# A change to a kernel

A Trainium2 kernel in raw Bass. Each change is traced through the code before it is run; then its result is given, and at the end why.

## The inputs

From the reference program:

~~~python
kernel_name = 'mk_perceiver_d1_seqx_r2_65d08a'
~~~

The reference program's inputs, by name, type and shape:

~~~text
x: float32 [16, 64, 512]
ctx_1024: float32 [16, 1601, 512]
L0_xattn_Wq: float32 [512, 512]
L0_xattn_bq: float32 [512]
L0_xattn_Wk: float32 [512, 512]
L0_xattn_bk: float32 [512]
L0_xattn_Wv: float32 [512, 512]
L0_xattn_bv: float32 [512]
L0_attn_Wq: float32 [64, 512]
L0_attn_Wk: float32 [64, 512]
L0_attn_Wphi: float32 [64]
L0_attn_Wy_w: float32 [512, 512]
L0_attn_Wy_b: float32 [512]
L0_attn_We_w: float32 [512, 64]
L0_attn_We_b: float32 [512]
L0_ffn_gate_weight: float32 [8, 512]
L0_ffn_e_score_correction_bias: float32 [8]
L0_ffn_gate_proj: float32 [8, 256, 512]
L0_ffn_up_proj: float32 [8, 256, 512]
L0_ffn_down_proj: float32 [8, 512, 256]
~~~

## The kernel

This version passes the check below. Parts that the changes do not touch are left out, as marked.

~~~python
from contextlib import ExitStack
import concourse.bass as bass
from concourse import mybir
F32 = mybir.dt.float32
F32R = mybir.dt.float32r
I32 = mybir.dt.int32
ALU = mybir.AluOpType
ACT = mybir.ActivationFunctionType
AX = mybir.AxisListType
ds = bass.ds
LN_EPS = 1e-5
EPS_RHO = 1e-8
# ... lines 13 to 15 left out
P = 128
def perceiver_kernel(nc, x, ctx, ctx_t, wq, bq, wk, bk, wv_t, bv, wqk_t, wphi, wy_t, wy_b, we_t, we_b,
                     gate_t, gate_bias, gu_t, down_t, out):
    B, SQ, D = x.shape
    SK = ctx.shape[1]
    A = wphi.shape[0]
    E, _, I2 = gu_t.shape
    I = I2 // 2
    KD = D // P
    NP = B * SQ // P
    BP = P // SQ
# ... lines 27 to 31 left out
    RING = 10
    NC8 = SQ * SQ // 512
    LOW = 8
    POOL_CONSTS = 14
    GATE_CONSTS = POOL_CONSTS + 5
# ... lines 37 to 39 left out
    STRIP = P // 4
# ... lines 41 to 54 left out
    assert (B, SQ, D, A, NT, I) == (16, 64, 512, 64, 13, 256) and BP == 2
    def width(c):
        return min(CW, SK - c * CW)
    x_pairs = x.rearrange("(p b) s d -> p (b s) d", b=BP)
# ... lines 59 to 63 left out
    with ExitStack() as stack:
        base = (nc.sbuf_base + 63) // 64 * 64
        cursor = [base]
        def place(name, shape, dt=F32, at=None):
            n = 4
            for s in shape[1:]:
                n *= s
            where = cursor[0] if at is None else at
            if at is None:
                cursor[0] += (n + 31) // 32 * 32
            return nc.alloc_sbuf_tensor_at(name, shape, dt, offset=where)
# ... lines 75 to 78 left out
        CHUNK = BP * KD * CW * 4
        at_keys = region(NCH * CHUNK)
        keys = place("keys", [P, NCH, BP * KD, CW], at=at_keys)
# ... lines 82 to 92 left out
                        ("single", NP * E), ("wanted", len(LOADS) * 2)):
            plan[name] = place(name, [P, n], at=at_plan[0])
            at_plan[0] += (n * 4 + 31) // 32 * 32
        assert at_plan[0] <= at_keys + 24576
        at_plan[0] = at_keys + 40960 + 4 * 2048
        for name, n in (("pos", (NP + 1) * E), ("half_at", 24), ("chunk_at", E + 1), ("dump_at", 2 * NTILE),
                        ("token_id0", 2 * NP), ("token_id1", 2 * NP), ("parts", 2 * E), ("base", 2 * E), ("past", E),
                        ("whole", 1), ("room", 1), ("fit", E), ("used_whole", E), ("used_half", E), ("used", E), ("after", E),
                        ("top", E), ("step", E), ("shift", E), ("slot", 2 * NP), ("slot_i", 2 * NP), ("within", 2 * NP),
                        ("start_of", 2 * NP), ("value", 2 * NP), ("expert_f", 16), ("expert_n", 16)):
            plan[name] = place(name, [P, n], I32 if name in ("slot_i", "within", "expert_n") else F32, at=at_plan[0])
            at_plan[0] += (n * 4 + 31) // 32 * 32
        assert at_plan[0] <= at_keys + NCH * CHUNK
        x1t_lo2 = place("x1t_lo2", [P, KD, 512], F32R, at=at_keys + (NCH - 1) * CHUNK)
        at_vals = region(BP * RING * D * 4)
# ... lines 108 to 115 stand in the diff
        dn_raw[3] = place("dn_raw3", [P, I // P, D], at=at_vals + 28672)
        dn_raw.append(place("dn_raw5", [P, I // P, D], at=at_vals + 36864))
        at_proj = region(4 * KD * D * 4)
        wv_hi = place("wv_hi", [P, KD, D], F32R, at=at_proj)
        wv_lo = place("wv_lo", [P, KD, D], F32R, at=at_proj + 8192)
        wv_raw = place("wv_raw", [P, KD, D], F32, at=at_proj + 8192)
        wy_hi = place("wy_hi", [P, KD, D], F32R, at=at_proj + 16384)
        wy_lo = place("wy_lo", [P, KD, D], F32R, at=at_proj + 24576)
        wy_raw = place("wy_raw", [P, KD, D], F32, at=at_proj + 24576)
        dn_raw.append(place("dn_raw6", [P, I // P, D], at=at_proj + 4096))
        gu_raw += [place(f"gu_raw{j}", [P, KD, I2], at=at_proj + 8192 * (j - 4)) for j in (5, 6, 7)]
        xt_f = [place("xt_f0", [P, KD, P], at=at_vals + 32768), place("xt_f1", [P, KD, P], at=at_proj)]
        at_plane = region(SQ * SQ * 4)
        plane = place("plane", [P, SQ * SQ], at=at_plane)
        assert at_plane == at_proj + 32768
        got = place("got", [P, 2, NP, D], at=at_proj + 16384)
        gu_hi = [place(f"gu_hi{j}", [P, KD, I2], F32R, at=at_plane + 8192 * j) for j in range(2)]
        gu_lo = [place(f"gu_lo{j}", [P, KD, I2], F32R, at=at) for j, at in enumerate(
                 [at_keys, at_keys + 8192, at_vals, at_vals + 8192, at_vals + 16384] + [at_proj + 8192 * j for j in (1, 2, 3)])]
        xt_hi = [place("xt_hi0", [P, KD, P], F32R, at=at_vals + 32768), place("xt_hi1", [P, KD, P], F32R, at=at_proj)]
        x3t_late = [place(f"x3t{j}", [P, KD, P], at=at_plane + 2048 * (j - 6)) for j in (6, 7)]
        vals_first = place("vals_first", [P, NT - RING, BP, D], at=at_plane)
# ... lines 138 to 174 left out
        small = {"score": place("score", [P, NP * E])}
        small.update(early)
        small.update(plan)
# ... lines 178 to 184 left out
        bv_b = place("bv_b", [P, D])
        bwe_b = place("bwe_b", [P, D])
        we2 = place("we2", [P, D])
        wqk_sb = place("wqk_sb", [P, KD, P])
# ... lines 189 to 204 left out
        tmp = place("tmp", [P, D])
        x3t = [place(f"x3t{j}", [P, KD, P], at=at) for j, at in enumerate((at_norm, at_vy, at_tmp))]
        x3t += [x3t_probs] + x3t_mid + x3t_late
        small["masked0"] = place("masked0", [P, 4 * E])
        for name, n in (("ones", 2), ("bq_c", KD), ("bk_c", KD), ("kbias", KD), ("cq", NP), ("c0", 1), ("phi_c", 1),
# ... lines 210 to 213 left out
            small[name] = place(name, [P, n])
        small["gbias"] = place("gbias", [P, E])
        small["before"] = place("before", [P, E * E])
        small["expert_no"] = place("expert_no", [P, E])
        small["picked"] = place("picked", [P, (NP + 1) * E])
        lower = place("lower", [P, P])
        ones_sq = place("ones_sq", [P, P])
        gate_sb = place("gate_sb", [P, KD, E])
# ... lines 222 to 228 left out
        for name, n in (("choice1", 2 * E), ("grp1", E), ("grank1", E), ("gmask1", E), ("kept1", 2 * E), ("rank1", 2 * E),
                        ("index1", 2 * E), ("higher1", 2), ("s12", 2 * NP), ("wsum", NP), ("winv", NP),
                        ("score_m", 2 * NP * E)):
            small[name] = place(name, [P, n], at=at_late[0])
# ... lines 233 to 235 left out
        ps = stack.enter_context(nc.psum_tensor("ps", [P, 8, 512], F32))
        TRA, TRB, OUT, ACC = 4, 5, 6, 7
        def sem(name):
            return stack.enter_context(nc.semaphore(name))
        x_all_in, bias_in = sem("x_all_in"), sem("bias_in")
        wqk_in = [sem(f"wqk_in{k}") for k in range(KD)]
        x_all_in2 = sem("x_all_in2")
        proj_in, small_in = sem("proj_in"), sem("small_in")
        keys_in = [sem(f"keys_in{c}") for c in range(NCH)]
        vals_in = [sem(f"vals_in{g}") for g in range(len(GROUPS))]
        x_in_sem = sem("x_in_sem")
        gu_in = [sem(f"gu_in{j}") for j in range(NGU)]
        dn_in = [sem(f"dn_in{j}") for j in range(NDN)]
        xg_in = [sem(f"xg_in{j}") for j in range(4)]
        n3_out = sem("n3_out")
        o_out = [sem(f"o_out{j}") for j in range(2)]
        got_in = [sem(f"got_in{c}") for c in range(4)]
        plan_const, ids_mm, ids_ok, one_hot_ok, grid_ok, xt_f_ok = (sem("plan_const"), sem("ids_mm"), sem("ids_ok"),
# ... lines 254 to 262 stand in the diff
            sem("ln1_stat"), sem("ln1_sd"), sem("ln1_rs"), sem("ln1_ok"), sem("ln1_tr"), sem("ln1_hi"),
            sem("turned_lo"), sem("cq_ok"))
        q_mm, q_ok = sem("q_mm"), sem("q_ok")
        wsplit_hi, wsplit_lo = sem("wsplit_hi"), sem("wsplit_lo")
        q_ready, x_added, scored, max_step, ebias_ok, exp_done = (sem("q_ready"), sem("x_added"), sem("scored"),
                                                                   sem("max_step"), sem("ebias_ok"), sem("exp_done"))
        probs_tr, pt_act, pt_dve, pv_done, rinv_step, attended_ok = (sem("probs_tr"), sem("pt_act"), sem("pt_dve"),
                                                                     sem("pv_done"), sem("rinv_step"),
                                                                     sem("attended_ok"))
        o_tr, o_hi, o_lo, vproj, x1_ok, ln2_stat, ln2_sd, ln2_rs, ln2_ok = (
            sem("o_tr"), sem("o_hi"), sem("o_lo"), sem("vproj"), sem("x1_ok"), sem("ln2_stat"), sem("ln2_sd"),
            sem("ln2_rs"), sem("ln2_ok"))
        n_tr, n_f, n_hi, n_lo, qk_mm, qk_ok, vy_mm, vy_ok = (sem("n_tr"), sem("n_f"), sem("n_hi"), sem("n_lo"),
                                                             sem("qk_mm"), sem("qk_ok"), sem("vy_mm"), sem("vy_ok"))
        relu_act = sem("relu_act")
# ... lines 278 to 296 left out
        LOGIT_BANK = (OUT, GU, TRB)
# ... lines 298 to 300 left out
        X3_BANK = [ACC, TRB, ACC, TRA, GU, XT, ACC, TRA]
        LATE_SPREAD = [TRA, ACC, OUT, TRB]
# ... lines 303 to 318 left out
        SUM_BANK = [TRA, OUT, TRB, GU, ACC, XT, HT, O]
        SUM_ORDER = [0, 2, 1, 3, 4, 5, 6, 7]
        DVE_PICKS, POOL_PICKS, PE_PICKS = (0, 2, 3), (1, 4), (5, 6, 7)
        def diagonal(t, w):
            at = (2 * PE_PICKS.index(t) + w) * P
            return vy[:, at:at + P] if at < D else tmp[:, at - D:at - D + P]
# ... lines 325 to 339 left out
        def _(sp):
            half = NP // 2
            x_rows = x_pairs.rearrange("n p d -> p n d")
            for k in range(KD):
                sp.dma_start(wq_sb[:, k, :], wq[k * P:(k + 1) * P, :]).then_inc(wqk_in[k], 16)
            sp.dma_start(rows3[:, 0:half, :], x_rows[:, 0:half, :]).then_inc(x_all_in, 16)
            sp.dma_start(rows3[:, half:, :], x_rows[:, half:, :]).then_inc(x_all_in2, 16)
            def load_keys(p, c):
                if not (isinstance(p, int) and p == 0):
                    sp.wait_ge(scored, p * NCH - NCH + c + 1)
                sp.dma_start(keys[:, c, :, 0:width(c)],
                             ctx_t_rows[:, ds(p * (BP * KD), BP * KD), c * CW:c * CW + width(c)]
                             ).then_inc(keys_in[c], 16)
            def load_vals(p, g):
# ... lines 354 to 357 left out
                if g == 3 and not first:
                    sp.wait_ge(pv_done, p * 4 + 1)
                elif not first:
                    sp.wait_ge(pv_done, p * 4)
                for b in range(BP):
                    full = hi - lo if hi < NT else hi - lo - 1
                    start = (p * BP + b) * SK
                    sp.dma_start(into[:, slot:slot + full, b, :],
                                 ctx_flat[ds(start + lo * P, full * P), :].rearrange("(n p) d -> p n d", p=P)
                                 ).then_inc(vals_in[g], 16)
                    if hi == NT:
                        sp.dma_start(into[0:TAIL, slot + full, b, :],
                                     ctx_flat[ds(start + (NT - 1) * P, TAIL), :]).then_inc(vals_in[g], 16)
            def load_x(p):
                if not (isinstance(p, int) and p == 0):
                    sp.wait_ge(x1_ok, p)
# ... lines 374 to 379 stand in the diff
            sp.wait_ge(vrep_mm, 1)
            sp.wait_ge(bias_mm, 2)
            load_vals(0, 0)
            load_vals(0, 1)
            sp.wait_ge(cq_ok, NP)
            load_vals(0, 2)
            sp.wait_ge(q_mm, 2 * KD)
            load_keys(0, 3)
            load_x(0)
            load_vals(0, 3)
            def pair_loads(p, before):
                load_keys(p, 0)
                if before is not None:
                    load_vals(before, 3)
                load_keys(p, 1)
# ... lines 395 to 400 left out
            with sp.Fori(2, NP - 1) as p:
                pair_loads(p, p - 1)
            def store_n3(t):
                sp.wait_ge(ln3_ok, t + 1)
                sp.dma_start(n3d[t * P:(t + 1) * P, :], rows3[:, t, :]).then_inc(n3_out, 16)
            def expert_of(i):
                return sp.value_load(expert_i[0:1, i:i + 1], min_val=0, max_val=E - 1)
            def load_gu(n, e):
                if n >= NGU:
                    sp.wait_ge(gu_mm, LOADS[n - NGU] + 1)
                elif n >= 6:
                    sp.wait_ge(vy_mm, NP)
                elif n == 5:
                    sp.wait_ge(vproj, NP)
                elif n >= 2:
                    sp.wait_ge(pv_done, NP * 4)
                sp.dma_start(gu_raw[n % NGU][:], gu_t[ds(e, 1)].rearrange("e (p k) n -> p (e k) n", p=P)
                             ).then_inc(gu_in[n % NGU], 16)
            def load_dn(n, e):
                if n >= NDN:
                    sp.wait_ge(down_mm, LOADS[n - NDN] + 1)
                elif n == 6:
                    sp.wait_ge(vproj, NP)
                elif n in (1, 3, 5):
                    sp.wait_ge(pv_done, NP * 4)
                sp.dma_start(dn_raw[n % NDN][:], down_t[ds(e, 1)].rearrange("e (p k) n -> p (e k) n", p=P)
                             ).then_inc(dn_in[n % NDN], 16)
            def stored(i):
                for j in range(2):
                    sp.wait_ge(o_out[j], 16 * ((i - j) // 2 + 1))
            def load_picks(t):
                arrived = got_in[t] if t < 4 else keys_in[t - 4]
                sp.dma_start(got[:, :, t, :], ys[0:DUMP, :].rearrange("(w t p) d -> t p w d", w=2, p=P)[t]).then_inc(arrived, 16)
            def store_rows(t):
                sp.wait_ge(y_ok, SUM_ORDER.index(t) + 1)
                sp.dma_start(out_rows[t], rows3[:, t, :]).then_inc(out_done, 16)
# ... lines 437 to 447 left out
            sp.wait_ge(scored, NP * NCH)
            sp.wait_ge(expert_ok, 1)
# ... lines 450 to 462 left out
            sp.wait_ge(expert_ok, 2)
# ... lines 464 to 470 left out
            sp.wait_ge(zeros_out, 32)
# ... lines 472 to 475 left out
            sp.wait_ge(out_done, NP * 16)
        @block.gpsimd
        def _(pool):
            pool.memset(ident[:], 0.0).then_inc(pool_const, 1)
            pool.memset(sel_f[:], 0.0).then_inc(pool_const, 1)
            pool.memset(ex_t[:], 0.0).then_inc(pool_const, 1)
            pool.memset(ew_t[:], 0.0).then_inc(pool_const, 1)
            pool.memset(phi_sel[:], 0.0).then_inc(pool_const, 1)
            pool.memset(small["before"][:], 1.0).then_inc(pool_const, 1)
            pool.memset(small["low_rows"][:], 0.0).then_inc(pool_const, 1)
            pool.wait_ge(pool_const, 7)
            pool.affine_select(out=ident[:], in_=ident[:], compare_op=ALU.not_equal, fill=1.0, base=0,
                               pattern=[[-1, P]], channel_multiplier=1).then_inc(pool_const, 1)
            bf = small["before"][:, :].rearrange("p (e f) -> p e f", e=E)
            pool.affine_select(out=bf, in_=bf, compare_op=ALU.is_gt, fill=0.0, base=0,
                               pattern=[[1, E], [-1, E]], channel_multiplier=0).then_inc(pool_const, 1)
            for low in range(2):
                if low:
                    pool.wait_ge(pool_const, 11)
                for b in range(BP):
                    v = sel_f[:, :, b * A:(b + 1) * A].rearrange("p (g j) a -> p g j a", j=4)
                    pool.affine_select(out=v, in_=v, compare_op=ALU.not_equal, fill=1.0, base=-b - LOW * low,
                                       pattern=[[-2, 2], [-32, 4], [0, A]], channel_multiplier=1
                                       ).then_inc(pool_const, 1)
            v = small["low_rows"][:, :].rearrange("p (j r) -> p j r", j=4)
            pool.affine_select(out=v, in_=v, compare_op=ALU.not_equal, fill=-1.0, base=-LOW,
                               pattern=[[-32, 4], [-1, 4]], channel_multiplier=1).then_inc(pool_const, 1)
            pool.memset(lower[:], 1.0).then_inc(pool_const, 1)
            pool.memset(ones_sq[:], 1.0).then_inc(pool_const, 1)
            pool.memset(small["picked"][:], 0.0).then_inc(pool_const, 1)
            pool.iota(small["expert_no"][:], [[1, E]], base=0, channel_multiplier=0,
                      allow_small_or_imprecise_dtypes=True).then_inc(pool_const, 1)
            pool.wait_ge(pool_const, POOL_CONSTS + 4)
            pool.affine_select(out=lower[:], in_=lower[:], compare_op=ALU.is_gt, fill=0.0, base=0,
                               pattern=[[1, P]], channel_multiplier=-1).then_inc(pool_const, 1)
            def pair_inputs(p):
# ... lines 512 to 515 left out
                pool.tensor_tensor(x_in[:], x_in[:], bv_b[:], ALU.add).then_inc(x_added, 1)
            pool.wait_ge(x_all_in, 16)
            pool.wait_ge(q_ok, KD)
            pool.wait_ge(small_in, 16 * 10)
# ... lines 520 to 524 left out
            pool.iota(small["iota_p"][:], [[1, HALF]], base=0, channel_multiplier=0,
                      allow_small_or_imprecise_dtypes=True).then_inc(plan_const, 1)
            pool.iota(small["half_at"][:], [[HALF, 24]], base=0, channel_multiplier=0,
                      allow_small_or_imprecise_dtypes=True).then_inc(plan_const, 1)
            pool.iota(small["chunk_at"][:], [[P, E + 1]], base=0, channel_multiplier=0,
                      allow_small_or_imprecise_dtypes=True).then_inc(plan_const, 1)
            pool.iota(small["dump_at"][:], [[HALF, 2 * NTILE]], base=DUMP, channel_multiplier=1,
                      allow_small_or_imprecise_dtypes=True).then_inc(plan_const, 1)
            for g in range(2):
                pool.iota(small[f"token_id{g}"][:], [[NP * P, 2], [P, NP]], base=-DUMP - P * STAGE[g][0], channel_multiplier=1,
                          allow_small_or_imprecise_dtypes=True).then_inc(plan_const, 1)
            wanted = small["wanted"][:, :].rearrange("p (n s) -> p n s", s=2)
# ... lines 537 to 583 left out
                    pool.wait_ge(plan_const, 16)
                    pool.indirect_dma_start(ys, bass.IndirectOffsetOnAxis(ap=row_i[:, n:n + 1], axis=0), zeros[:], None
                                            ).then_inc(zeros_out, 16)
            pool.wait_ge(restored, NP)
            for n, t in enumerate(POOL_PICKS):
                r = rows3[:, t, :]
                for w in range(2):
                    pool.wait_ge(picks_scaled, 2 * n + w + 1)
                    if w:
                        pool.wait_ge(x_added, NP + 2 * n + 1)
                    pool.tensor_tensor(r, r, got[:, w, t, :], ALU.add).then_inc(x_added, 1)
        @block.scalar
        def _(act):
            for k in range(KD):
                act.dma_start(wk_sb[:, k, :], wk[k * P:(k + 1) * P, :]).then_inc(wqk_in[k], 16)
# ... lines 599 to 614 stand in the diff
                at = slice(4 * h, 4 * h + 4)
                act.wait_ge(ln1_stat, 4 * h + 4)
                root_of_var(small["sd1"][:, at], small["mv1"][:, :].rearrange("p (n t) -> p n t", t=2)[:, at, 1], ln1_sd)
            def high_m(m):
                act.wait_ge(m_mm, m + 1)
                act.copy(m_hi[:, m, :], ps[:, m, :]).then_inc(m_hi_ok, 1)
            def high_x1(t):
                act.wait_ge(ln1_tr, t + 1)
                act.copy((x1t_hi if t < 4 else x1t_hi2)[:, :, (t % 4) * P:(t % 4 + 1) * P],
                         ps[:, OUT + t % 2, :].rearrange("p (k n) -> p k n", k=KD)).then_inc(ln1_hi, 1)
            root1(0)
            high_m(0)
            high_m(1)
            high_x1(0)
# ... lines 629 to 636 stand in the diff
            act.copy(wy_hi[:], wy_raw[:]).then_inc(wsplit_hi, 1)
            act.wait_ge(pool_const, POOL_CONSTS)
            act.copy(sel[:], sel_f[:]).then_inc(sel_ok, 1)
            def exp_scores(p):
                if not (isinstance(p, int) and p == 0):
                    act.wait_ge(probs_tr, p * 4)
                    act.wait_ge(rinv_step, p * 2)
                act.wait_ge(ebias_ok, p + 1)
                for c in range(NCH):
                    act.activation(probs[:, c * CW:c * CW + width(c)], ps[:, c, 0:width(c)], ACT.Exp,
                                   bias=small["ebias"][:, 0:1], accum_out=small["sums"][:, c:c + 1]
                                   ).then_inc(exp_done, 1)
            def copy_norm_t(p):
                act.wait_ge(n_tr, p + 1)
                v = ps[:, TRA, :].rearrange("p (k n) -> p k n", k=KD)
# ... lines 652 to 656 left out
            def copy_probs_t(p, groups=(1, 3)):
                for g in groups:
# ... lines 659 to 661 left out
                    ins = act.copy(probs_t[:, lo:lo + full, :],
                                   ps[:, TRB, 0:full * P].rearrange("p (k n) -> p k n", n=P))
                    if hi == NT:
                        ins = act.copy(probs_t[0:TAIL, NT - 1, :], ps[0:TAIL, TRB, full * P:(full + 1) * P])
                    ins.then_inc(pt_act, 1)
            def root_half(p, h):
# ... lines 668 to 672 left out
                act.activation(v, v, ACT.Sqrt, bias=small["eps_rho"][:, 0:1]).then_inc(root_ok, 1)
# ... lines 674 to 677 left out
            def copy_o_t(p):
                act.wait_ge(o_tr, p + 1)
                act.copy(nt_hi[:], ps[:, TRA, :].rearrange("p (k n) -> p k n", k=KD)).then_inc(o_hi, 1)
# ... lines 681 to 685 left out
            def root2(p):
                act.wait_ge(ln2_stat, p * 2 + 2)
                root_of_var(small["sd2"][:], small["mv2"][:, 1:2], ln2_sd)
            def root3(lo, hi):
                act.wait_ge(ln3_stat, hi)
                root_of_var(small["sd3"][:, lo:hi],
                            small["mv3"][:, :].rearrange("p (n t) -> p n t", t=2)[:, lo:hi, 1], ln3_sd)
# ... lines 693 to 699 left out
            def gate_score(g):
                lo, hi = SETS[g]
                act.wait_ge(logit_mm, hi)
                act.activation(small["score"][:, lo * E:hi * E], ps[:, LOGIT_BANK[g], 0:(hi - lo) * E], ACT.Sigmoid
# ... lines 704 to 829 left out
                    copy_x(i + 1)
                if 8 < i < NTILE - 1:
                    evict_o(i - 1)
                copy_ht(i)
                if i + 2 in PARTED:
                    high_gu(i + 2)
            act.wait_ge(w12_ok, 1)
            for t in POOL_PICKS:
                wait_picks(act, t)
                for w in range(2):
                    act.activation(got[:, w, t, :], got[:, w, t, :], ACT.Copy, scale=w12[:, w * NP + t:w * NP + t + 1]
                                   ).then_inc(picks_scaled, 1)
        @block.vector
        def _(dve):
            sm = small
# ... lines 845 to 858 stand in the diff
                    dve.bn_stats(sm["st1"][:, 6 * t:6 * t + 6], rows3[:, t, :]).then_inc(ln1_rs, 1)
                for t in range(4 * h, 4 * h + 4):
                    dve.wait_ge(ln1_rs, t + 1 + h)
                    dve.bn_aggr(sm["mv1"][:, 2 * t:2 * t + 2], sm["st1"][:, 6 * t:6 * t + 6]).then_inc(ln1_stat, 1)
            def apply1(h):
                at = slice(4 * h, 4 * h + 4)
                dve.wait_ge(ln1_sd, h + 1)
                dve.reciprocal(sm["rs1"][:, at], sm["sd1"][:, at]).then_inc(ln1_rs, 1)
                dve.wait_ge(ln1_rs, 5 * h + 5)
                for t in range(4 * h, 4 * h + 4):
                    dve.tensor_scalar(rows3[:, t, :], rows3[:, t, :], sm["mv1"][:, 2 * t:2 * t + 1],
                                      sm["rs1"][:, t:t + 1], ALU.subtract, ALU.mult).then_inc(ln1_ok, 1)
            def low_m(m):
                dve.wait_ge(m_hi_ok, m + 1)
                dve.tensor_tensor(m_lo[:, m, :], ps[:, m, :], m_hi[:, m, :].bitcast(F32), ALU.subtract
                                  ).then_inc(m_lo_ok, 1)
            def low_x1(t):
                at = slice((t % 4) * P, (t % 4 + 1) * P)
                hi, lo = (x1t_hi, x1t_lo) if t < 4 else (x1t_hi2, x1t_lo2)
                dve.wait_ge(ln1_hi, t + 1)
                dve.tensor_tensor(lo[:, :, at], ps[:, OUT + t % 2, :].rearrange("p (k n) -> p k n", k=KD),
# ... lines 880 to 900 stand in the diff
            dve.wait_ge(bias_ok, 3)
            for t in range(NP):
                dve.tensor_tensor_reduce(out=ex[:], in0=rows3[:, t, :],
                                         in1=v_rep[:], scale=1.0, scalar=0.0, op0=ALU.mult, op1=ALU.add,
                                         accum_out=sm["cq"][:, t:t + 1]).then_inc(cq_ok, 1)
                dve.wait_ge(cq_ok, t + 1)
            dve.tensor_scalar(sm["cq"][:], sm["cq"][:], sm["c0"][:, 0:1], None, ALU.add).then_inc(cq_ok, 1)
            for h in range(2):
                for m in range(KD):
                    dve.wait_ge(q_mm, h * KD + m + 1)
                    dve.tensor_scalar(rows3[:, 4 * h:4 * h + 4, m * P:(m + 1) * P],
                                      ps[:, 4 * h + m, :].rearrange("p (t n) -> p t n", t=4), sm["kbias"][:, m:m + 1], None,
                                      ALU.add).then_inc(q_ok, 1)
            dve.wait_ge(wsplit_hi, 1)
            dve.tensor_tensor(wv_lo[:], wv_raw[:], wv_hi[:].bitcast(F32), ALU.subtract).then_inc(wsplit_lo, 1)
            dve.wait_ge(wsplit_hi, 2)
            dve.tensor_tensor(wy_lo[:], wy_raw[:], wy_hi[:].bitcast(F32), ALU.subtract).then_inc(wsplit_lo, 1)
            dve.wait_ge(small_in, 16 * 10)
            dve.wait_ge(pool_const, POOL_CONSTS)
            dve.reduce_sum(sm["minus_low"][:], sm["low_rows"][:], AX.X).then_inc(vec_const, 1)
            for b in range(BP):
                for g in range(2):
                    for at in (g * 2 + b, LOW + g * 2 + b):
                        dve.tensor_copy(phi_sel[b * A:(b + 1) * A, g, at:at + 1], sm["phi_c"][b * A:(b + 1) * A, :]
                                        ).then_inc(phi_ok, 1)
            dve.tensor_tensor(bwe_b[:], bwe_b[:], tmp[:], ALU.add).then_inc(bwe_ok, 1)
            dve.wait_ge(cq_ok, NP + 1)
            dve.wait_ge(vec_const, 6)
            def chunk_max(p, c):
                dve.wait_ge(scored, p * NCH + c + 1)
                dve.reduce_max(sm["mx"][:, c:c + 1], ps[:, c, 0:width(c)], AX.X).then_inc(max_step, 1)
            def row_max(p):
                dve.wait_ge(max_step, p * 6 + 4)
                dve.reduce_max(sm["mx1"][:], sm["mx"][:], AX.X).then_inc(max_step, 1)
# ... lines 935 to 941 left out
            def denominators(p):
                dve.wait_ge(den_mm, p + 1)
                dve.tensor_copy(sm["den"][:], ps[:, TRB, 0:1]).then_inc(den_ok, 1)
# ... lines 945 to 948 left out
            def finish_pair(p):
                dve.wait_ge(part_mm, p + 1)
                dve.scalar_tensor_tensor(out=tmp[:], in0=bwe_b[:], scalar=sm["den"][:, 0:1], in1=ps[:, OUT, :],
# ... lines 952 to 954 left out
                dve.scalar_tensor_tensor(out=row(p), in0=tmp[:], scalar=sm["rden"][:, 0:1], in1=row(p),
# ... lines 956 to 959 left out
            def low_norm_t(p):
                dve.wait_ge(n_hi, p + 1)
                dve.tensor_tensor(nt_lo[:], ps[:, TRA, :].rearrange("p (k n) -> p k n", k=KD),
                                  nt_hi[:].bitcast(F32), ALU.subtract).then_inc(n_lo, 1)
            def copy_qk(p):
# ... lines 965 to 967 left out
                for b in range(BP):
                    dve.tensor_copy(q2[b * A:(b + 1) * A, :], ps[0:A, TRB, b * SQ:(b + 1) * SQ])
                    ins = dve.tensor_copy(k2[b * A:(b + 1) * A, :], ps[A:2 * A, TRB, b * SQ:(b + 1) * SQ])
# ... lines 971 to 990 left out
            def copy_probs_t(p, groups):
                for g in groups:
                    lo, hi = GROUPS[g]
                    dve.wait_ge(probs_tr, p * 4 + g + 1)
                    dve.tensor_copy(probs_t[:, lo:hi, :],
                                    ps[:, TRA, 0:(hi - lo) * P].rearrange("p (k n) -> p k n", n=P)).then_inc(pt_dve, 1)
            def normalise(p):
                dve.wait_ge(exp_done, p * NCH + NCH)
                dve.reduce_sum(sm["ssum"][:], sm["sums"][:], AX.X).then_inc(rinv_step, 1)
# ... lines 1000 to 1004 left out
            def low_o_t(p):
                dve.wait_ge(o_hi, p + 1)
                dve.tensor_tensor(nt_lo[:], ps[:, TRA, :].rearrange("p (k n) -> p k n", k=KD),
                                  nt_hi[:].bitcast(F32), ALU.subtract).then_inc(o_lo, 1)
            def pairwise_softmax(p):
                dve.wait_ge(s16_mm, p + 1)
                v = ps[:, TRB, :].rearrange("p (i j) -> p i j", j=SQ)
                dve.reduce_max(sm["mx16"][:], v, AX.X).then_inc(s16_max, 1)
# ... lines 1013 to 1036 left out
            def gather_ex_t(p):
                dve.wait_ge(ex_tr, p + 1)
                for b in range(BP):
                    for par in range(2):
                        dst = ex_t[b * SQ:(b + 1) * SQ, b * SQ:(b + 1) * SQ].rearrange(
                            "p (g j m s) -> p g j m s", g=2, j=4, m=4)[:, :, :, :, par]
                        src = ps[par * SQ:(par + 1) * SQ, TRB, :].rearrange(
# ... lines 1044 to 1052 left out
            def sum_products(p, half):
                dve.wait_ge(prod, p * NC8 + (half + 1) * NC8 // 2)
                h = SQ // 2
                dve.reduce_sum(ew[:, half * h:(half + 1) * h],
                               plane[:, half * h * SQ:(half + 1) * h * SQ].rearrange("p (i j) -> p i j", j=SQ),
                               AX.X).then_inc(ew_red, 1)
            def place_sums(p):
                dve.wait_ge(ew_red, p * 2 + 2)
                for b in range(BP):
                    ins = dve.tensor_copy(ew_t[b * A:(b + 1) * A, b * SQ:(b + 1) * SQ], ew[b * A:(b + 1) * A, :])
# ... lines 1063 to 1087 left out
            def beaten(g, out_name, in_name, n):
# ... lines 1089 to 1098 left out
                link(dve.reduce_sum(sm[out_name][:, 0:T * n].rearrange("p (t e) -> p t e", e=n),
                                    beat[:, 0:T, 0:n, 0:n], AX.X))
            def pick_groups(g):
# ... lines 1102 to 1110 left out
                dve.wait_ge(pool_const, GATE_CONSTS)
                link(dve.tensor_tensor(sm[f"choice{s}"][:, 0:n].rearrange("p (t e) -> p t e", e=E), score,
                                       sm["gbias"][:, :].unsqueeze(1).to_broadcast([P, T, E]), ALU.add))
# ... lines 1114 to 1128 left out
            def mark_higher(g):
# ... lines 1130 to 1138 left out
                link(dve.reduce_max(sm[f"higher{s}"][:, 0:T], index, AX.X))
# ... lines 1140 to 1145 left out
            def bases():
# ... lines 1147 to 1151 left out
                link(dve.reduce_sum(sm["base"][:, :].rearrange("p (s e) -> p s e", s=2), sums, AX.X))
# ... lines 1153 to 1157 left out
                dve.tensor_tensor(sm["after"][:], sm["base"][:, 0:E], sm["parts"][:, 0:E], ALU.add)
# ... lines 1159 to 1169 left out
            def experts(g):
# ... lines 1171 to 1179 left out
                link(dve.reduce_sum(sm["expert_f"][:, 0:m], sm["started"][:, 0:m * 2 * E].rearrange("p (n s) -> p n s", s=2 * E),
                                    AX.X))
# ... lines 1182 to 1185 left out
            def mark_rows(g):
# ... lines 1187 to 1190 left out
                link(dve.reduce_sum(by_token(g, "slot"), slot_m, AX.X))
# ... lines 1192 to 1213 left out
            def measure_full():
# ... lines 1215 to 1225 left out
                link(dve.reduce_sum(whole, over, AX.X))
# ... lines 1227 to 1259 left out
            def plan_rest():
# ... lines 1261 to 1271 left out
                link(dve.reduce_sum(whole, over, AX.X))
# ... lines 1273 to 1287 left out
            def weigh():
# ... lines 1289 to 1292 left out
                link(dve.reduce_sum(sm["s12"][:], sm["score_m"][:, :].rearrange("p (w e) -> p w e", e=E), AX.X))
# ... lines 1294 to 1331 left out
            def take_row_weights():
                dve.wait_ge(ids_mm, 3)
                for j in range(2):
                    for h in range(2):
                        ins = dve.tensor_copy(row_w[h * HALF:(h + 1) * HALF, j:j + 1],
                                              ps[0:HALF, TRA, 2 * j + h:2 * j + h + 1])
# ... lines 1338 to 1528 left out
                    dve.wait_ge(restored, NP)
                    weigh_late(0)
            add_picks(0)
            weigh_late(1)
            add_picks(2)
            add_sums(0)
            add_picks(3)
            for t in SUM_ORDER[1:]:
                add_sums(t)
        @block.tensor
        def _(pe):
            def turn_rows(t):
                pe.wait_ge(ln1_ok, t + 1)
                if t >= 2:
                    pe.wait_ge(turned_lo, t - 1)
# ... lines 1544 to 1566 stand in the diff
                    pe.wait_ge(turned_lo, 4 * h + 4)
                for k in range(KD):
                    ins = split3(pe, ps[:, 4 * h + m, :], m_hi[:, k, m * P:(m + 1) * P],
                                 m_lo[:, k, m * P:(m + 1) * P], hi[:, k, :], lo[:, k, :], k == 0, k == KD - 1)
                ins.then_inc(q_mm, 1)
            for k in range(KD):
# ... lines 1573 to 1602 stand in the diff
                queries(1, m)
            def scores(p, chunks):
                if 0 in chunks:
                    pe.wait_ge(q_ready, p + 1)
                for c in chunks:
                    pe.wait_ge(keys_in[c], p * 16 + 16)
                    if isinstance(p, int) and p == 0:
                        pe.wait_ge(q_ok, c + 1)
                    elif isinstance(p, int) and p == 1:
                        pe.wait_ge(exp_done, c + 1)
                    elif c == 0:
                        pe.wait_ge(exp_done, p * NCH - NCH + 1)
                    else:
                        pe.wait_ge(prod, p * NC8 - 2 * NC8 + c + 5)
                    for k in range(KD):
                        for b in range(BP):
# ... lines 1619 to 1622 left out
            def first_part(p):
# ... lines 1624 to 1626 left out
                pe.matmul(ps[:, TRB, 0:2], ex_t[:], small["ones"][:], start=True, stop=True).then_inc(den_mm, 1)
# ... lines 1628 to 1631 left out
            def second_part(p):
                pe.wait_ge(ew_ok, p + 1)
                pe.matmul(ps[:, OUT, :], ew_t[:], we2[:], start=False, stop=True).then_inc(part_mm, 1)
            def norm_t(p):
                pe.wait_ge(ln2_ok, p + 1)
                pe.wait_ge(o_lo, p + 1)
                for k in range(KD):
                    ins = pe.transpose(ps[:, TRA, k * P:(k + 1) * P], norm[:, k * P:(k + 1) * P], ident[:])
                ins.then_inc(n_tr, 1)
            def pairwise_qk(p):
# ... lines 1642 to 1648 left out
                for k in range(KD):
                    ins = pe.matmul(ps[:, TRB, 0:P], wqk_sb[:, k, :], nt_f[:, k, :], start=(k == 0),
# ... lines 1651 to 1665 left out
            def turn_probs(p, pairwise, groups=range(4)):
                for g in groups:
# ... lines 1668 to 1682 left out
                    for n in range(lo, hi):
                        w = P if n < NT - 1 else TAIL
                        ins = pe.transpose(ps[0:w, TRA + g % 2, (n - lo) * P:(n - lo + 1) * P],
                                           probs[:, n * P:n * P + w], ident[:])
                    ins.then_inc(probs_tr, 1)
            def attend(p, g, tiles=None):
# ... lines 1689 to 1699 left out
                for n in range(lo, hi):
                    w = P if n < NT - 1 else TAIL
                    for b in range(BP):
# ... lines 1703 to 1706 left out
            def turn_attended(p):
                pe.wait_ge(attended_ok, p + 1)
                for k in range(KD):
                    ins = pe.transpose(ps[:, TRA, k * P:(k + 1) * P], norm[:, k * P:(k + 1) * P], ident[:])
                ins.then_inc(o_tr, 1)
            def pairwise_scores(p):
                if isinstance(p, int) and p == 0:
                    pe.wait_ge(phi_ok, 8)
                if not (isinstance(p, int) and p == NP - 1):
                    pe.wait_ge(pt_act, p * 2 + 4)
                for c in range(NC8):
# ... lines 1718 to 1720 left out
                    ins = pe.matmul(ps[32 * j:32 * j + 32, TRB, :], phi_sel[:, c // 4, :],
# ... lines 1722 to 1738 left out
            def turn_ex(p):
                pe.wait_ge(s16_exp, p + 1)
                for m in range(4):
                    ins = pe.transpose(ps[:, TRB, m * P:(m + 1) * P], ex[:, m * P:(m + 1) * P], ident[:])
                ins.then_inc(ex_tr, 1)
            def spread_ex(p, lo, hi):
# ... lines 1745 to 1759 left out
                for c in range(lo, hi):
                    if c >= 4:
                        pe.wait_ge(prod, p * NC8 + c - 4 + 1)
                    strip = slice(c % 4 * STRIP, (c % 4 + 1) * STRIP)
# ... lines 1764 to 1773 left out
            def logits(t):
                g = set_of(t)
                pe.wait_ge(x3_f, t + 1)
                if t == 0:
                    pe.wait_ge(small_in, 16 * 10)
# ... lines 1779 to 1782 left out
                for k in range(KD):
                    ins = pe.matmul(ps[:, LOGIT_BANK[g], j * E:(j + 1) * E], x3t[t][:, k, :],
                                    gate_sb[:, k, :], start=(k == 0), stop=(k == KD - 1))
                ins.then_inc(logit_mm, 1)
            def count(g):
                lo, hi = ((0, NA), (NA, NP))[g]
                T = hi - lo
                picked = small["picked"][:, lo * E:(hi + 1) * E]
# ... lines 1791 to 1793 left out
                for t in range(T):
                    ins = pe.matmul(ps[:, COUNT_BANK[g], (t + 1) * E:(T + 1) * E].rearrange(
                                        "p (u e) -> p u e", e=E), ones_sq[:],
# ... lines 1797 to 1799 left out
            def ids(g):
# ... lines 1801 to 1809 left out
                grid = small["grid"][:, 0:2 * T * n].rearrange("p (n i) -> p n i", i=n)
# ... lines 1811 to 2007 left out
            def weights_of_rows():
                pe.wait_ge(last_ok, 1)
                n = 2 * NP
                for j in range(n):
                    ins = pe.matmul(ps[0:HALF, TRA, 0:4], one_hot[:, j // NP, j % NP, :], last_grid[:, j, :],
# ... lines 2013 to 2055 left out
def kernel(**inputs):
# ... lines 2057 to 2062 left out
    arrays = {
# ... lines 2064 to 2071 left out
        "bv": laid(i["L0_xattn_bv"]),
        "wqk_t": laid(np.concatenate([i["L0_attn_Wq"], i["L0_attn_Wk"]], 0).T),
        "wphi": laid(i["L0_attn_Wphi"]),
        "wy_t": laid(i["L0_attn_Wy_w"].T),
        "wy_b": laid(i["L0_attn_Wy_b"]),
        "we_t": laid(i["L0_attn_We_w"].T),
        "we_b": laid(i["L0_attn_We_b"]),
        "gate_t": laid(i["L0_ffn_gate_weight"].T),
        "gate_bias": laid(i["L0_ffn_e_score_correction_bias"]),
# ... lines 2081 to 2090 left out
~~~

## The check

Each version is built for the chip and then run in the instruction-level simulator with its race detector on. The run must end, and the outputs must be finite and agree with the reference within bounds. A version can fail by a data race, a semaphore race, a deadlock, NaN or inf, wrong values, a read of memory that it has not written, or a refusal by the build. The simulator fills memory that was never written with NaN and refuses most reads of bytes that still belong to an earlier tile.

## Change 1, to the kernel above

~~~diff
--- before.py
+++ after.py
@@ -108,8 +108,11 @@
         vals = place("vals", [P, RING, BP, D], at=at_vals)
         wq_sb = place("wq_sb", [P, KD, D], at=at_vals)
         wk_sb = place("wk_sb", [P, KD, D], at=at_vals + 8192)
-        bq_rep = place("bq_rep", [P, KD, P], at=at_vals + 36864)
-        bk_rep = place("bk_rep", [P, KD, P], at=at_vals + 32768)
+        bq_z = place("bq_z", [P, KD, STRIP], at=at_vals + 16384)
+        bk_z = place("bk_z", [P, KD, STRIP], at=at_vals + 16896)
+        v_parts = place("v_parts", [P, D], at=at_vals + 18432)
+        kbias_parts = place("kbias_parts", [P, D], at=at_vals + 20480)
+        bias_both = place("bias_both", [P, KD], at=at_vals + 22528)
         v_rep = place("v_rep", [P, D], at=at_vals + 34816)
         gu_raw += [place(f"gu_raw{j}", [P, KD, I2], at=at_vals + 8192 * (j - 2)) for j in (2, 3, 4)]
         dn_raw[1] = place("dn_raw1", [P, I // P, D], at=at_vals + 24576)
@@ -254,9 +257,10 @@
                                                                     sem("one_hot_ok"), sem("grid_ok"), sem("xt_f_ok"))
         out_done = sem("out_done")
         zeros_out, last_ok, picks_scaled = sem("zeros_out"), sem("last_ok"), sem("picks_scaled")
-        pool_const, bk_rep_ok, phi_ok, bwe_ok, vec_const = (sem("pool_const"), sem("bk_rep_ok"), sem("phi_ok"),
+        pool_const, bias_z_ok, phi_ok, bwe_ok, vec_const = (sem("pool_const"), sem("bias_z_ok"), sem("phi_ok"),
                                                             sem("bwe_ok"), sem("vec_const"))
         sel_ok = sem("sel_ok")
+        strips_mm, parts_ok = sem("strips_mm"), sem("parts_ok")
         m_mm, m_hi_ok, m_lo_ok, vrep_mm, bias_mm, bias_ok = (sem("m_mm"), sem("m_hi_ok"), sem("m_lo_ok"),
                                                              sem("vrep_mm"), sem("bias_mm"), sem("bias_ok"))
         ln1_stat, ln1_sd, ln1_rs, ln1_ok, ln1_tr, ln1_hi, turned_lo, cq_ok = (
@@ -374,6 +378,16 @@
                 sp.dma_start(x_in[:], x_pairs[p]).then_inc(x_in_sem, 16)
             load_keys(0, 0)
             load_keys(0, 1)
+            sp.dma_start(bv_b[:], bv.partition_broadcast(P)).then_inc(small_in, 16)
+            sp.dma_start(bwe_b[:], we_b.partition_broadcast(P)).then_inc(small_in, 16)
+            sp.dma_start(tmp[:], wy_b.partition_broadcast(P)).then_inc(small_in, 16)
+            sp.dma_start(small["gbias"][:], gate_bias.partition_broadcast(P)).then_inc(small_in, 16)
+            sp.dma_start(gate_sb[:], gate_t.rearrange("(k p) n -> p k n", p=P)).then_inc(small_in, 16)
+            sp.dma_start(wqk_sb[:], wqk_t.rearrange("(k p) n -> p k n", p=P)).then_inc(small_in, 16)
+            for b in range(BP):
+                sp.dma_start(we2[b * A:(b + 1) * A, :], we_t).then_inc(small_in, 16)
+                sp.dma_start(small["phi_c"][b * A:(b + 1) * A, :], wphi.rearrange("(a n) -> a n", n=1)
+                              ).then_inc(small_in, 16)
             sp.dma_start(wv_raw[:], wv_t.rearrange("(k p) n -> p k n", p=P)).then_inc(proj_in, 16)
             sp.dma_start(wy_raw[:], wy_t.rearrange("(k p) n -> p k n", p=P)).then_inc(proj_in, 16)
             load_keys(0, 2)
@@ -599,16 +613,6 @@
                 if k == 0:
                     act.dma_start(small["bq_c"][:], bq).then_inc(bias_in, 16)
                     act.dma_start(small["bk_c"][:], bk).then_inc(bias_in, 16)
-            act.dma_start(bv_b[:], bv.partition_broadcast(P)).then_inc(small_in, 16)
-            act.dma_start(bwe_b[:], we_b.partition_broadcast(P)).then_inc(small_in, 16)
-            act.dma_start(tmp[:], wy_b.partition_broadcast(P)).then_inc(small_in, 16)
-            act.dma_start(small["gbias"][:], gate_bias.partition_broadcast(P)).then_inc(small_in, 16)
-            act.dma_start(gate_sb[:], gate_t.rearrange("(k p) n -> p k n", p=P)).then_inc(small_in, 16)
-            act.dma_start(wqk_sb[:], wqk_t.rearrange("(k p) n -> p k n", p=P)).then_inc(small_in, 16)
-            for b in range(BP):
-                act.dma_start(we2[b * A:(b + 1) * A, :], we_t).then_inc(small_in, 16)
-                act.dma_start(small["phi_c"][b * A:(b + 1) * A, :], wphi.rearrange("(a n) -> a n", n=1)
-                              ).then_inc(small_in, 16)
             def root_of_var(out_ap, var_ap, done):
                 act.activation(out_ap, var_ap, ACT.Sqrt, bias=small["eps_ln"][:, 0:1]).then_inc(done, 1)
             def root1(h):
@@ -629,8 +633,10 @@
             high_x1(1)
             high_m(2)
             high_m(3)
+            high_x1(2)
+            high_x1(3)
             root1(1)
-            for t in range(2, NP):
+            for t in range(4, NP):
                 high_x1(t)
             act.wait_ge(proj_in, 32)
             act.copy(wv_hi[:], wv_raw[:]).then_inc(wsplit_hi, 1)
@@ -845,14 +851,13 @@
             dve.memset(sm["ones"][:], 1.0).then_inc(vec_const, 1)
             dve.memset(sm["eps_ln"][:], LN_EPS).then_inc(vec_const, 1)
             dve.memset(sm["eps_rho"][:], EPS_RHO).then_inc(vec_const, 1)
-            dve.memset(bk_rep[:], 1.0).then_inc(vec_const, 1)
-            dve.memset(bq_rep[:], 1.0).then_inc(vec_const, 1)
+            dve.memset(bk_z[:], 0.0).then_inc(vec_const, 1)
+            dve.memset(bq_z[:], 0.0).then_inc(vec_const, 1)
             dve.wait_ge(vec_const, 5)
             dve.wait_ge(bias_in, 32)
-            for k in range(KD):
-                dve.tensor_scalar(bq_rep[:, k, 0:2], bq_rep[:, k, 0:2], sm["bq_c"][:, k:k + 1], None, ALU.mult)
-                ins = dve.tensor_scalar(bk_rep[:, k, :], bk_rep[:, k, :], sm["bk_c"][:, k:k + 1], None, ALU.mult)
-            ins.then_inc(bk_rep_ok, 1)
+            dve.tensor_copy(bk_z[:, :, 0], sm["bk_c"][:]).then_inc(bias_z_ok, 1)
+            dve.tensor_copy(bq_z[:, :, 0], sm["bq_c"][:]).then_inc(bias_z_ok, 1)
+            dve.tensor_tensor(bias_both[:], sm["bk_c"][:], sm["bq_c"][:], ALU.mult).then_inc(bias_z_ok, 1)
             def stats1(h):
                 dve.wait_ge((x_all_in, x_all_in2)[h], 16)
                 for t in range(4 * h, 4 * h + 4):
@@ -880,21 +885,25 @@
                                   hi[:, :, at].bitcast(F32), ALU.subtract).then_inc(turned_lo, 1)
             stats1(0)
             apply1(0)
-            stats1(1)
+            dve.wait_ge(strips_mm, 2)
+            dve.tensor_copy(v_parts[:], ps[:, TRA, :]).then_inc(parts_ok, 1)
+            dve.tensor_copy(kbias_parts[:], ps[:, TRB, :]).then_inc(parts_ok, 1)
             low_x1(0)
             low_x1(1)
-            for m in range(KD):
-                low_m(m)
+            low_m(0)
+            low_m(1)
             low_x1(2)
             low_x1(3)
+            low_m(2)
+            low_m(3)
+            stats1(1)
             dve.wait_ge(vrep_mm, 1)
             dve.tensor_copy(v_rep[:], ps[:, TRA, :]).then_inc(bias_ok, 1)
             apply1(1)
-            dve.wait_ge(bias_mm, 1)
-            dve.tensor_copy(sm["kbias"][:], ps[:, TRB, :].rearrange("p (m n) -> p m n", n=P)[:, :, 0]
+            dve.wait_ge(bias_mm, 2)
+            dve.tensor_copy(sm["kbias"][:], ps[:, TRB, 0:2 * KD].rearrange("p (m n) -> p m n", n=2)[:, :, 0]
                             ).then_inc(bias_ok, 1)
-            dve.wait_ge(bias_mm, 2)
-            dve.tensor_copy(sm["c0"][:], ps[:, TRA, 0:1]).then_inc(bias_ok, 1)
+            dve.reduce_sum(sm["c0"][:], ps[:, TRB, 2 * KD:3 * KD], AX.X).then_inc(bias_ok, 1)
             for t in range(4, NP):
                 low_x1(t)
             dve.wait_ge(ln1_ok, NP)
@@ -1544,23 +1553,27 @@
                 for k in range(KD):
                     ins = pe.transpose(ps[:, OUT + t % 2, k * P:(k + 1) * P], rows3[:, t, k * P:(k + 1) * P], ident[:])
                 ins.then_inc(ln1_tr, 1)
-            def wk_bias(m):
+            def bias_strips(bank, columns, w):
                 for k in range(KD):
-                    ins = pe.matmul(ps[:, TRB, m * P:m * P + 2], wk_sb[:, k, m * P:(m + 1) * P], bq_rep[:, k, 0:2],
-                                    start=(k == 0), stop=(k == KD - 1))
-                if m == KD - 1:
-                    ins.then_inc(bias_mm, 1)
+                    ins = pe.matmul(ps[k * STRIP:(k + 1) * STRIP, bank, :], columns[:, k, :], w[:, k, :], start=True, stop=True)
+                ins.then_inc(strips_mm, 1)
+            def bias_columns():
+                pe.wait_ge(parts_ok, 2)
+                for m in range(KD):
+                    ins = pe.matmul(ps[:, TRB, 2 * m:2 * m + 2], kbias_parts[:, m * P:(m + 1) * P], small["ones"][:],
+                                    start=True, stop=True)
+                ins.then_inc(bias_mm, 1)
+                pe.wait_ge(bias_z_ok, 3)
+                pe.matmul(ps[:, TRB, 2 * KD:3 * KD], ones_sq[:], bias_both[:], start=True, stop=True).then_inc(bias_mm, 1)
             def multiply_weights(k, columns):
                 for m in columns:
                     ins = pe.matmul(ps[:, m, :], wq_sb[:, k, m * P:(m + 1) * P], wk_sb[:, k, :], start=(k == 0),
                                     stop=(k == KD - 1))
                     if k == KD - 1:
                         ins.then_inc(m_mm, 1)
-            def v_rows(lo, hi):
-                for k in range(lo, hi):
-                    ins = pe.matmul(ps[:, TRA, :], bk_rep[:, k, :], wq_sb[:, k, :], start=(k == 0), stop=(k == KD - 1))
-                if hi == KD:
-                    ins.then_inc(vrep_mm, 1)
+            def v_rows():
+                pe.wait_ge(parts_ok, 2)
+                pe.matmul(ps[:, TRA, :], ones_sq[:], v_parts[:], start=True, stop=True).then_inc(vrep_mm, 1)
             def queries(h, m):
                 hi, lo = ((x1t_hi, x1t_lo), (x1t_hi2, x1t_lo2))[h]
                 if m == 0:
@@ -1573,30 +1586,26 @@
                 pe.wait_ge(wqk_in[k], 32)
                 if k < KD - 1:
                     multiply_weights(k, range(KD))
+            pe.wait_ge(bias_z_ok, 2)
+            bias_strips(TRA, bk_z, wq_sb)
+            bias_strips(TRB, bq_z, wk_sb)
             multiply_weights(KD - 1, (0, 1))
-            pe.wait_ge(pool_const, POOL_CONSTS)
+            pe.wait_ge(pool_const, POOL_CONSTS + 2)
             turn_rows(0)
             turn_rows(1)
             multiply_weights(KD - 1, (2, 3))
-            pe.wait_ge(bk_rep_ok, 1)
-            v_rows(0, 2)
+            v_rows()
             turn_rows(2)
             turn_rows(3)
-            v_rows(2, KD)
-            for m in range(KD):
-                wk_bias(m)
-            pe.wait_ge(bias_ok, 1)
-            for k in range(KD):
-                ins = pe.matmul(ps[:, TRA, 0:2], bk_rep[:, k, :], bq_rep[:, k, 0:2], start=(k == 0), stop=(k == KD - 1))
-            ins.then_inc(bias_mm, 1)
+            bias_columns()
             pe.wait_ge(m_lo_ok, KD)
             queries(0, 0)
+            queries(0, 1)
             turn_rows(4)
             turn_rows(5)
-            queries(0, 1)
+            queries(0, 2)
             turn_rows(6)
             turn_rows(7)
-            queries(0, 2)
             queries(0, 3)
             pe.wait_ge(bias_ok, 3)
             for m in range(KD):
~~~

### Trace

1. The hunks in order.
- SBUF names: `bq_rep`/`bk_rep` give way to `bq_z`, `bk_z`, `v_parts`, `kbias_parts` and `bias_both`, at `at_vals` + 16384 to 22544.
- Semaphores: `bk_rep_ok` becomes `bias_z_ok`; `strips_mm` and `parts_ok` are new.
- SP gains the ten `small_in` loads after `load_keys(0, 1)`; ACT loses them.
- ACT: `high_x1(2)` and `high_x1(3)` move ahead of `root1(1)`.
- DVE: zero fills, column copies and a product replace the replicated bias.
- DVE: copies of banks TRA and TRB are added, `low_*` is reordered, `stats1(1)` moves later, and `kbias`/`c0` are read from TRB.
- PE: `bias_strips`, `bias_columns` and a one-matmul `v_rows` are added, the pool wait becomes `POOL_CONSTS + 2`, and the query order shifts.

2. SBUF placement. `wq_sb` is 0–8192 and `wk_sb` 8192–16384. `bq_z` is 4*32*4 = 512 bytes, 16384–16896, and `bk_z` is 16896–17408. `v_parts` is 18432–20480, `kbias_parts` 20480–22528, and `bias_both` is 16 bytes from 22528. `v_rep` stays at 34816. None of these overlap. All lie inside `vals`, whose slots are 4096 bytes, so slots 4 and 5 cover the new names.

3. Can `load_vals` overwrite them too early? SP holds `sp.wait_ge(vrep_mm, 1)` and `sp.wait_ge(bias_mm, 2)` before any value load. The last PE readers are `v_rows` for `v_parts`, the first `bias_mm` for `kbias_parts`, and the second `bias_mm` for `bias_both`. The strips and every `multiply_weights` come earlier in PE order, and the Trainium skill's TensorE page has matmuls start and complete in program order. So `bias_mm` = 2 covers all the readers. The DVE writers precede those matmuls through `bias_z_ok` and `parts_ok`. The GROUPS line and several placements are left out, so overlap with an unseen name cannot be checked; no printed one conflicts here.

4. Bias columns. Five memsets raise `vec_const` to 5; DVE waits for 5 and for `bias_in` 32, then copies [P, 4] into column 0 of each strip and multiplies the two columns. `bias_z_ok` reaches 1, 2, 3 in DVE order. PE waits for 2 before the strips, which need both `*_z`, and for 3 before reading `bias_both`. Each reader is covered.

5. Strips. For k = 0..3 the output is `ps[k * STRIP:(k + 1) * STRIP, bank, :]`, partitions 0–31, 32–63, 64–95 and 96–127. The stationary operand is [128, 32] and the moving one [128, 512]. One bank, 512 columns and a start at a multiple of 32 are legal: the skill's TensorE page takes the column tile from the output's start partition. Does each `start=True` spoil its neighbours? Nothing accumulates here, and the bits cleared belong to that quadrant. Banks 0–3, with open groups, are not touched. All 32 rows of every quadrant are written, rows 1–31 as zeros, so the 128-partition copies read no unwritten PSUM. The k loop has already waited for `wqk_in[3]`, so all of `wq_sb` and `wk_sb` is present.

6. Arithmetic. Row 32k of `v_parts` is the sum over p of bk[p,k]*wq[p,k,:]; `ones_sq` sums all 128 partitions, giving the same v on every partition as the former replicated product. `kbias_parts[:, m*P:(m+1)*P]` against `small["ones"]` [P, 2] gives column m of `kbias` in TRB columns 2m and 2m+1, and the read `0:2*KD` with `[:, :, 0]` takes 0, 2, 4, 6. For `c0`, `ones_sq` times `bias_both` fills columns 8–11, and `reduce_sum` adds the four. The values agree.

7. Is `ones_sq` written before `v_rows`? Counting `pool_const`: 7 memsets, `ident` 8, `before` 9, `sel_f` 10–13, `low_rows` 14, `lower` 15, `ones_sq` 16. `POOL_CONSTS + 2` = 16. The increments come from one queue, which the skill calls strict FIFO, so 16 means `ones_sq` is filled. The intermediate pool waits, at 7 and 11, do not depend on PE.

8. PSUM reuse. TRA: strips, DVE copy, then `v_rows` after `parts_ok` 2, then the `v_rep` copy after `vrep_mm`. TRB: strips, copy, `bias_columns` after `parts_ok` 2, then DVE reads only after `bias_mm` 2, when both TRB writes are complete. The old `pe.wait_ge(bias_ok, 1)` guarded a TRA write that no longer exists. Banks 4–7 are rewritten by `queries(1, m)` after `bias_ok` 3 and `turned_lo` 8. Banks 0–3 are rewritten after `m_lo_ok` KD. OUT and ACC rows keep the `turned_lo` t-1 wait.

9. Could the new order deadlock? DVE: `apply1(0)` needs `root1(0)`, first on ACT. `strips_mm` 2 needs only weights and `bias_z_ok`. `low_x1(0)`/`(1)` need ACT `high_x1(0)`/`(1)`, which follow `high_m(0)`/`(1)`; PE issues those m groups and turns before `v_rows`. `low_x1(2)` needs `turn_rows(2)`, which needs `turned_lo` 1, already passed. `low_m(2)`/`(3)` need `high_m(2)`/`(3)`, issued before `high_x1(2)`. Then `stats1(1)` satisfies `root1(1)`, which ACT reaches after `high_x1(3)`. Had ACT kept `root1(1)` before `high_x1(2)`, a cycle would exist; the move removes it. `turn_rows(4)` needs `apply1(1)`, which needs `vrep_mm`, issued earlier on PE. The chain ends.

10. `ln1_rs` counts: 1–4 from statistics, 5 from the reciprocal, 6–9, then 10. The waits `t + 1 + h` = 6..9 and `5 * h + 5` = 10 match, as stats and apply keep their relative order.

11. Query order: `q_mm` still advances m = 0, 1, 2, 3 for h = 0. DVE writes rows 0–3 for those, and `turn_rows(4..7)` reads rows 4–7, so moving turns between queries does not conflict. Rows 4–7 are overwritten only after `q_mm` 5, past all turns.

12. The moved loads: 6 + 2*2 = 10 transfers, `small_in` = 160, and the printed waiters ask for 160. No SP wait precedes them in the printed lines, and the destinations were previously filled without waits. Nothing is lost.

13. The riskiest access is the strip and partial storage under the coming `vals` loads; it closes at `sp.wait_ge(bias_mm, 2)`. The second risk, the order between ACT and DVE, closes at `high_x1(3)` preceding `root1(1)`. No fault is found, so the forecast is a pass, with slight doubt for the lines left out.

Verdict before the run: it passes the check (chance of passing: 91 in 100).

### Result

The version passed the check. It also gave the right result on a Trainium2 chip.

## Why change 1 passed

A near version failed with a data race:

~~~text
PsumBankConflict: PSUM bank conflict (core 0): DVE READ(ps) and the earlier PE WRITE(ps) both use PSUM bank 5, partitions 0-31, and nothing orders them: the earlier instruction is PE instruction #46 and engine DVE is only synchronized with PE instructions through #45.
Prior Instruction I-3185 :  PE Matmult wait:S[bias_z_ok]>=3 out=[dt.float32@ps_set+2568:[[4096, 128], [1, 4]]] in=[dt.float32@bias_both_107_set:[[4, 128], [1, 4]], dt.float32@ones_sq_246_set:[[128, 128], [1, 128]]] start_tensor_calc=True stop_tensor_calc=True tile_size=(128, 128) tile_position=(0, 0)  update:S[bias_mm]++1
[cut]
~~~

From that version to this one:

~~~diff
--- before.py
+++ after.py
@@ -901,8 +901,7 @@
             dve.tensor_copy(v_rep[:], ps[:, TRA, :]).then_inc(bias_ok, 1)
             apply1(1)
-            dve.wait_ge(bias_mm, 1)
+            dve.wait_ge(bias_mm, 2)
             dve.tensor_copy(sm["kbias"][:], ps[:, TRB, 0:2 * KD].rearrange("p (m n) -> p m n", n=2)[:, :, 0]
                             ).then_inc(bias_ok, 1)
-            dve.wait_ge(bias_mm, 2)
             dve.reduce_sum(sm["c0"][:], ps[:, TRB, 2 * KD:3 * KD], AX.X).then_inc(bias_ok, 1)
             for t in range(4, NP):
~~~

The tightest place is bank TRB, index 5. `bias_columns` writes it twice: four matmuls put `kbias` in columns 0–7 and raise `bias_mm` to 1, then the `bias_both` matmul fills columns 8–11 and raises it to 2. DVE reads the first part with `tensor_copy` into `sm["kbias"]`. Different columns give no protection: the PSUM page says a TensorE write and a VectorE read collide by bank and 32-partition quadrant.

`dve.wait_ge(bias_mm, 2)` now stands before that copy, so both writes have finished before DVE touches the bank.

The near version waited only for 1 there. Its message shows the unordered pair: a DVE read in bank 5, and PE #46, the matmul with `bias_both` that updates `bias_mm`. The output `ps_set+2568` is 5 * 512 + 8, column 8. DVE was synchronized only through #45. The read is likely the `kbias` copy, since the `c0` reduction already waited for 2; the message does not name it.

In the earlier passing kernel, waiting for 1 before the copy was safe, because the `c0` matmul then wrote TRA, not TRB. The near version on a chip: not run; by the PSUM page it could raise `PSUM_COLLISION`.

The trace in hindsight. The deciding step is 8: "DVE reads only after `bias_mm` 2, when both TRB writes are complete". That is exactly the order the near version lacked. The recounts hold: `ones_sq` is the 16th `pool_const` increment, the `ln1_rs` waits are 6 to 9 then 10, and ten `small_in` loads give 160. Step 13 named the SBUF storage and the ACT order as the main risks and passed over the bank conflict that step 8 had closed. Step 3 left the `GROUPS` line and unseen placements open; the passing run finds no fault there on the simulator, and the chip run gave the right result.

To carry over. When a change moves a matmul's output into a PSUM bank that another engine reads, check that the reader's wait count covers the last matmul written there before the read, even if the columns differ.
